# Two transformer layers with cross-attention and mixture-of-experts feed-forward blocks

A Trainium2 kernel in raw Bass, and a series of changes to it. Each change is traced through the code, then its result is given.

PE, ACT, DVE, Pool and SP run as separate programs, ordered with each other only by counting semaphores; PE, ACT and DVE share the eight PSUM banks in `ps`. The first cross-attention has one head; the second has eight, each walking 6404 keys as 17 chunks of three 126-key tiles. For each head after the first, row maxima of the scores are found one head ahead (`max_scores` on PE, `chunk_maxima` on DVE), while the current head's scores are exponentiated on ACT and accumulated by `attend1` into bank `B_ACC`, which DVE zeroes at the head's start. Queries and keys are kept as a rounded part and a residual, made by `q_hi`/`q_lo` and `k_hi`/`k_lo` from banks `B_KP` and `B_AUX`. Semaphores such as `max_scored`, `max_reduced`, `c_qproj`, `c_qlo` and `c_acczero` hand each bank from one engine to the next.

## The inputs

The reference program's inputs, by name, type and shape:

~~~text
x: float32 [1, 1024, 128]
ctx_768: float32 [1, 6404, 96]
L0_xattn_Wq: float32 [128, 128]
L0_xattn_bq: float32 [128]
L0_xattn_Wk: float32 [96, 128]
L0_xattn_bk: float32 [128]
L0_xattn_Wv: float32 [96, 128]
L0_xattn_bv: float32 [128]
L0_ffn_Wg: float32 [8, 128]
L0_ffn_ln_scale: float32 [8, 128]
L0_ffn_ln_bias: float32 [8, 128]
L0_ffn_W1: float32 [8, 128, 32]
L0_ffn_b1: float32 [8, 32]
L0_ffn_W2: float32 [8, 32, 128]
L0_ffn_b2: float32 [8, 128]
L1_xattn_Wq: float32 [128, 512]
L1_xattn_Wk: float32 [96, 512]
L1_xattn_Wv: float32 [96, 512]
L1_xattn_Wo: float32 [512, 128]
L1_xattn_bo: float32 [128]
L1_ffn_gw: float32 [128, 32]
L1_ffn_gb: float32 [32]
L1_ffn_w1: float32 [32, 128, 64]
L1_ffn_b1: float32 [32, 64]
L1_ffn_w3: float32 [32, 128, 64]
L1_ffn_b3: float32 [32, 64]
L1_ffn_w2: float32 [32, 64, 128]
L1_ffn_b2: float32 [32, 128]
L1_ffn_sw1: float32 [128, 128]
L1_ffn_sb1: float32 [128]
L1_ffn_sw3: float32 [128, 128]
L1_ffn_sb3: float32 [128]
L1_ffn_sw2: float32 [128, 128]
L1_ffn_sb2: float32 [128]
~~~

## The kernel

This version passes the check below. Parts that the changes do not touch are left out, as marked.

~~~python
from contextlib import ExitStack
import concourse.bass as bass
from concourse import mybir
F32 = mybir.dt.float32
F32R = mybir.dt.float32r
BF16 = mybir.dt.bfloat16
U32 = mybir.dt.uint32
ALU = mybir.AluOpType
ACT = mybir.ActivationFunctionType
AX = mybir.AxisListType.X
P = 128
TOK = 1024
TT = TOK // P
HALF = TOK // 2
D = 128
KEYS = 6404
CD = 96
KT = 126
TILES = 51
CH = 3
CHUNKS = TILES // CH
CK = CH * KT
PADDED = TILES * KT
PAD_AT = KEYS - (TILES - 1) * KT
HEADS = 8
HD = 64
E0, H0 = 8, 32
EG0 = P // H0
G0 = E0 // EG0
E1, H1 = 32, 64
G1 = E1 * H1 // P
GROUPS, TOPK, TOPG = 8, 4, 4
EPS = 1e-5
PAD_SCORE = -1e30
PAIR_W = 3 * P + 2
B_S, B_MX, B_KP, B_AUX, B_ACC = 0, 3, 5, 6, 7
Q_BANKS = (B_KP, B_AUX)
UNROLL = 3
TURNS = (CHUNKS - 2) // UNROLL
def build_program(nc, x, ctx_rows, ctx_t, a_wq, a_bq, a_wkt, a_bk, a_wv, a_bv,
                  f0_wgt, f0_scale, f0_bias, f0_w1, f0_b1, f0_w2, f0_b2,
                  c_wq_in, c_wk_in, c_wv_in, c_wo_in, c_bo_in,
                  f1_gw, f1_gb, f1_pairs, f1_b2, f1_sb2,
                  ident_in, iota_in, spread0_in, spread1_in, out_t):
    with ExitStack() as ctx:
        def sb(name, shape, dt=F32):
            return ctx.enter_context(nc.sbuf_tensor(name, shape, dt))
        def sem(name):
            return ctx.enter_context(nc.semaphore(name))
        def sems(name, n):
            return [sem(f"{name}{i}") for i in range(n)]
        v_dram = nc.dram_tensor("v_scratch", [TILES, KT, HEADS * HD], F32, kind="Internal").ap()
        ps = ctx.enter_context(nc.psum_tensor("ps", [P, 8, HALF], F32))
# ... lines 54 to 157 left out
        def over_ctx(*shape):
            n, at = 1, used[0]
            for m in shape:
                n *= m
            used[0] += n
            flat = ctx_mem[:, at:at + n]
            return flat.rearrange("p (a b) -> p a b", a=shape[0]) if len(shape) == 2 else flat
# ... lines 165 to 177 left out
        def f32(ap):
            return ap.bitcast(F32)
        def halves(ap):
            return ap.rearrange("p (a b) -> p a b", a=2)
        def cols(half):
            return slice(half * HALF, (half + 1) * HALF)
        def flat(ap):
            return ap.rearrange("p a b -> p (a b)")
        def tile_cols(t):
            return slice(t * P, (t + 1) * P)
        @block.sync
        def _(sp):
# ... lines 190 to 229 left out
            sp.wait_ge(c_qproj, 1)
            sp.dma_start(wq1[:, :], c_wq_in[1]).then_inc(c_wq, 16)
            sp.wait_ge(c_kp, CHUNKS)
            sp.dma_start(wk1[:, :], c_wk_in[1]).then_inc(c_wk, 16)
            def load_v(h):
                sp.wait_ge(c_vslot[CH - 1], h * CHUNKS + 1)
                sp.dma_start(v_tiles[:, bass.ds((h + 1) % 2, 1)].rearrange("p b n d -> p (b n) d"),
                             v_dram_v[bass.ds(h + 1, 1)].rearrange("h p n d -> (h p) n d")).then_inc(c_vload, 16)
            with sp.Fori(0, HEADS - 2) as h:
                load_v(h)
                sp.wait_ge(c_qproj, h + 2)
                sp.dma_start(wq1[:, :], c_wq_in[bass.ds(h + 2, 1)].rearrange("a p c -> p (a c)")).then_inc(c_wq, 16)
                sp.wait_ge(c_kp, (h + 2) * CHUNKS)
                sp.dma_start(wk1[:, :], c_wk_in[bass.ds(h + 2, 1)].rearrange("a p c -> p (a c)")).then_inc(c_wk, 16)
# ... lines 244 to 254 left out
            for half in range(2):
                sp.wait_ge(g_fin[half], 1)
                sp.dma_start(out_t[:, cols(half)], x3_t[:, cols(half)]).then_inc(g_store, 16)
            sp.wait_ge(g_store, 32)
        @block.gpsimd
        def _(pool):
# ... lines 261 to 280 left out
            pool.wait_ge(a_qhi, 1)
            pool.tensor_copy(q_shift[0:CD, :], f32(q_max[0:CD, :])).then_inc(a_qcopy, 1)
            pool.wait_ge(a_qcopy, 1)
            pool.tensor_copy(q_pad[0:CD, :], f32(q_max[0:CD, :])).then_inc(a_qcopy, 1)
            pool.wait_ge(a_qcopy, 2)
            pool.wait_ge(slot_keys[CH - 1], CHUNKS)
# ... lines 287 to 294 left out
            pool.wait_ge(c_rows, 4)
            def add(j, width, last_add, both1, first=False):
                pool.wait_ge(exped[2 * j], both1)
                if width == TOK:
                    pool.wait_ge(exped[2 * j + 1], both1)
                pool.wait_ge(c_padd[(j - 1) % CH], last_add)
                other = zero_col[0:KT, :].to_broadcast([KT, TOK]) if first else psum_pool[:, 0:width]
                pool.tensor_tensor(psum_pool[:, 0:width], other, probs[:, j, 0:width], ALU.add).then_inc(c_padd[j], 1)
            def add_chunk(k, h=None):
                k1 = pool.snap(k + 1)
                both1 = pool.snap(k + (CHUNKS + 1))
                if h is not None:
                    pool.wait_ge(c_sums, h)
                add(0, TOK, k, both1, first=h is not None)
                add(1, TOK, k1, both1)
                add(2, HALF, k1, both1)
# ... lines 311 to 322 left out
        def _(act):
            def std_of(n):
                if n == 0:
                    act.wait_ge(consts, 3)
                act.wait_ge(ln_var, n + 1)
                act.activation(std[:, :], mean_var[:, :, 1], ACT.Sqrt, bias=eps_col[:, :]).then_inc(ln_std, 1)
            def turned(n, dst):
                act.wait_ge(tr_psum, 2 * n + 1)
                act.copy(dst[:, 0:HALF], ps[:, 6, :]).then_inc(tr_act, 1)
            for q in range(CH):
                part = slice(q * CHUNKS, (q + 1) * CHUNKS)
# ... lines 334 to 339 left out
            act.wait_ge(in_wv, 16)
            act.copy(wv1_hi[:, :], wv1_f).then_inc(a_wvs, 1)
            act.wait_ge(a_qk, 2)
            act.copy(halves(q_max[0:CD + 1, :]), ps[0:CD + 1, 0:2, :]).then_inc(a_qhi, 1)
            def v_keys(n, j):
                act.copy(kslot[0:CD, j, :, :].rearrange("p a k -> p (a k)"),
                         f32(keys_hl[0:CD, bass.ds(n, 1), :, :]).rearrange("p n a k -> p (n a k)")
                         ).then_inc(a_vkeys[j], 1)
            def v_evac(j, k1, sixteen_k):
                act.wait_ge(a_vproj[j], k1)
                act.wait_ge(a_vout[j], sixteen_k)
                act.copy(v_stage[:, j, :], ps[0:KT, 4 + j, :]).then_inc(a_vevac[j], 1)
            act.wait_ge(a_clo, CH)
            for j in range(CH):
# ... lines 354 to 364 left out
            def exp0(jj, kv, kp):
                act.wait_ge(attended[jj], kp)
                for half in range(2):
                    u = 2 * jj + half
                    act.wait_ge(scored[u], kv)
                    act.activation(probs[:, jj, cols(half)], ps[0:KT, u % 3, :], ACT.Exp,
                                   scale=float(D) ** -0.5).then_inc(exped[u], 1)
# ... lines 372 to 379 left out
            act.wait_ge(attended[CH - 1], CHUNKS)
            act.copy(o0[:, 0:HALF], ps[0:CD + 1, 6, :]).then_inc(a_o, 1)
            std_of(1)
            turned(1, xn_t)
            std_of(2)
            turned(2, xn_t)
            act.wait_ge(f_biassb, 1)
            for n in range(2 * G0):
                g, half = n // 2, n % 2
                act.wait_ge(f_hid, n + 1)
                act.activation(hid0[:, g, cols(half)], ps[:, 2 + n, :], ACT.Gelu, bias=hb0[:, g:g + 1]).then_inc(f_gelu, 1)
                if n == 0:
                    act.wait_ge(f_maskt, 1)
                    act.copy(halves(mask_t), ps[0:E0, 0:2, :]).then_inc(f_masktsb, 1)
            std_of(3)
            turned(3, xn_t)
            def q_hi(n):
                act.wait_ge(c_qproj, n + 1)
                act.wait_ge(c_qcopy, 2 * n)
                act.copy(halves(q_max[:, :]), ps[:, B_KP:B_AUX + 1, :]).then_inc(c_qhi, 1)
            def q_moving(n, part):
                slot = act.snap(n % 2) if not isinstance(n, int) else n % 2
                if part == 0:
                    act.wait_ge(c_qhi, n + 1)
                    dst, src = q_shift2[0:HD, bass.ds(slot, 1), :], q_max[0:HD, :]
                else:
                    act.wait_ge(c_qlo, n + 1)
                    dst, src = q_all2[:, bass.ds(slot, 1), :], q_max[:, :]
                act.copy(dst.rearrange("p a t -> p (a t)"), f32(src)).then_inc(c_qcopy, 1)
            def k_hi(g, kn, slots_read):
                act.wait_ge(c_kp, kn)
                if slots_read is not None:
                    act.wait_ge(slot_keys[CH - 1], slots_read)
                act.copy(keys_hl[:, bass.ds(g * CH, CH), 0, :],
                         ps[:, B_KP, 0:CK].rearrange("p (n k) -> p n k", k=KT)).then_inc(c_khi, 1)
            def tile1(parity, at, jj, both1, both, k):
                act.wait_ge(attended[jj], both)
                act.copy(vslot[:, jj, 0:HD],
                         v_head[:, bass.ds(parity, 1), bass.ds(at, HD)].rearrange("p a d -> p (a d)")).then_inc(c_vslot[jj], 1)
                act.wait_ge(c_padd[jj], k)
                if jj == CH - 1:
                    act.wait_ge(c_dadd, k)
                for half in range(2):
                    u = 2 * jj + half
                    act.wait_ge(scored[u], both1)
                    act.activation(probs[:, jj, cols(half)], ps[0:KT, u % 3, :], ACT.Exp,
                                   scale=float(HD) ** -0.5).then_inc(exped[u], 1)
            def step(parity, g, k, nxt, last=False, q_of=None):
                both = act.snap(k + CHUNKS)
                both1 = act.snap(k + (CHUNKS + 1))
                at = act.snap(g * (CH * HD)) if not isinstance(g, int) else g * CH * HD
                if nxt and q_of is None:
                    k_hi(g, both1, both1)
                tile1(parity, at + HD, 1, both1, both, k)
                if nxt and q_of is not None:
                    k_hi(g, both1, both1)
                if q_of is not None:
                    q_moving(q_of, 0)
                tile1(parity, at + 2 * HD, 2, both1, both, k)
                if q_of is not None:
                    q_moving(q_of, 1)
                if not last:
                    tile1(parity, at + 3 * HD, 0, act.snap(k + (CHUNKS + 2)), both1, act.snap(k + 1))
            def acc_out(h):
                act.wait_ge(attended[CH - 1], (h + 1) * CHUNKS)
                act.wait_ge(c_out, 2 * h - 2)
                act.copy(acc_raw[:, :], ps[:, B_ACC, :]).then_inc(c_acc, 1)
            def head(h, prev, nxt):
                if nxt:
                    q_hi(h + 1)
                if prev:
                    acc_out(h)
                act.wait_ge(c_vload, 16 * h + 16)
                parity = act.snap(h % 2)
                k0 = act.snap(h * CHUNKS)
                tile1(parity, 0, 0, act.snap(k0 + (CHUNKS + 1)), act.snap(k0 + CHUNKS), k0)
                step(parity, 0, k0, nxt, q_of=h + 1 if nxt else None)
                with act.Fori(0, TURNS) as n:
                    for u in range(UNROLL):
                        g = act.snap(n * UNROLL + (u + 1))
                        step(parity, g, act.snap(k0 + g), nxt)
                step(parity, CHUNKS - 1, act.snap(k0 + (CHUNKS - 1)), nxt, last=True)
            q_hi(0)
# ... lines 463 to 476 left out
            act.wait_ge(g_cwt, 1)
            act.copy(halves(cw_t), ps[0:E1, 1:3, :]).then_inc(g_cwtsb, 1)
            def act_item(s, half, i1, i0):
                act.wait_ge(g_u[half], i1)
                act.wait_ge(g_h[half], i0)
                act.activation(silu[:, half, :], ps[:, half, :], ACT.Silu,
                               bias=pair_w[:, s, 3 * P:3 * P + 1]).then_inc(g_silu[half], 1)
# ... lines 484 to 494 left out
        def _(dve):
# ... lines 496 to 510 left out
            def turned(n, dst):
                dve.wait_ge(tr_psum, 2 * n + 2)
                dve.tensor_copy(dst[:, HALF:TOK], ps[:, 7, :]).then_inc(tr_dve, 1)
            dve.wait_ge(in_x, 32)
            dve.tensor_scalar(neg_ident[:, :], ident[:, :], -1.0, None, ALU.mult).then_inc(neg_ready, 1)
# ... lines 516 to 518 left out
            dve.wait_ge(a_q, 2)
            dve.tensor_scalar(halves(q0_t), ps[:, 3:5, :], bq0[:, :], None, ALU.add).then_inc(a_qsb, 1)
            for q in range(CH):
                part = slice(q * CHUNKS, (q + 1) * CHUNKS)
# ... lines 523 to 531 left out
            with dve.Fori(0, CHUNKS) as g:
                k1 = dve.snap(g + 1)
                for i in range(TT):
                    dve.wait_ge(max_scored[i], k1)
                    dve.tensor_reduce(chunk_max[:, i, bass.ds(g, 1)], ps[:, i % 4, 0:CK], AX,
                                      ALU.max).then_inc(max_reduced[i], 1)
            dve.wait_ge(max_reduced[TT - 1], CHUNKS)
            dve.tensor_reduce(row_max[:, :], chunk_max[:, :, :], AX, ALU.max).then_inc(max_found, 1)
            def fill0(n, j):
                dve.tensor_copy(kslot[0:CD + 1, j, :, :].rearrange("p a k -> p (a k)"),
                                f32(keys_hl[0:CD + 1, bass.ds(n, 1), :, :]).rearrange("p n a k -> p (n a k)")
                                ).then_inc(slot_keys[j], 1)
# ... lines 544 to 547 left out
            dve.wait_ge(tr_act, 1)
            dve.wait_ge(tr_dve, 1)
            dve.wait_ge(a_vevac[CH - 1], CHUNKS)
            dve.memset(ps[:, 6:8, :], 0.0).then_inc(a_acczero, 1)
# ... lines 552 to 602 left out
            for n in range(2 * G0):
                g, half = n // 2, n % 2
                dve.wait_ge(f_gelu, n + 1)
                dve.wait_ge(f_spread, n + 1)
                dve.tensor_tensor(hid0[:, g, cols(half)], ps[:, (6 + n) % 8, :], hid0[:, g, cols(half)],
                                  ALU.mult).then_inc(f_masked, 1)
            dve.wait_ge(f_out, 1)
            dve.tensor_tensor(x_tok[:, :, :], ps[:, 2:4, :].rearrange("p b (t d) -> p (b t) d", d=D), x_tok[:, :, :],
                              ALU.add).then_inc(f_x, 1)
            dve.wait_ge(f_x, 1)
            layernorm(3, x_tok, xn)
            turned(3, xn_t)
            dve.wait_ge(in_c, 80)
            def q_lo(n):
                dve.wait_ge(c_qhi, n + 1)
                dve.tensor_tensor(halves(q_max[HD:P, :]), ps[HD:P, B_KP:B_AUX + 1, :], halves(f32(q_max[HD:P, :])),
                                  ALU.subtract).then_inc(c_qlo, 1)
            def k_lo(g, kn):
                dve.wait_ge(c_khi, kn)
                dve.tensor_tensor(keys_hl[0:HD, bass.ds(g * CH, CH), 1, :],
                                  ps[0:HD, B_KP, 0:CK].rearrange("p (n k) -> p n k", k=KT),
                                  f32(keys_hl[0:HD, bass.ds(g * CH, CH), 0, :]), ALU.subtract).then_inc(c_klo, 1)
            def chunk_maxima(i, g, kn, banks):
                dve.wait_ge(max_scored[i], kn)
                dve.tensor_reduce(chunk_max[:, i, bass.ds(g, 1)], ps[:, banks[i % len(banks)], 0:CK], AX,
                                  ALU.max).then_inc(max_reduced[i], 1)
            def fill1(n, j):
                dve.tensor_copy(kslot[:, j, :, :].rearrange("p a k -> p (a k)"),
                                f32(keys_hl[:, bass.ds(n, 1), :, :]).rearrange("p n a k -> p (n a k)")
                                ).then_inc(slot_keys[j], 1)
            def add_output(h, part, banks):
                dve.wait_ge(c_out, 2 * h - 1 + part)
                for t in range(4 * part, 4 * part + 4):
                    ins = dve.scalar_tensor_tensor(out=x_tok[:, t, :], in0=ps[:, banks[part], tile_cols(t % 4)],
                                                   scalar=rden[:, t:t + 1], in1=x_tok[:, t, :],
                                                   op0=ALU.mult, op1=ALU.add)
                ins.then_inc(c_x, 1)
            def reciprocals(h):
                dve.wait_ge(c_sums, h)
                dve.wait_ge(c_x, 2 * h - 2)
                dve.reciprocal(rden[:, :], ps[:, B_AUX, 2 * P:2 * P + TT]).then_inc(c_rden, 1)
                dve.wait_ge(c_rden, h)
            def step(g, k, nxt, fill_at, output_of=None, first=False, banks=(3, 4, B_AUX), found=None):
                both1 = dve.snap(k + (CHUNKS + 1))
                if nxt:
                    both_kn = dve.snap(k + (2 * CHUNKS + 1))
                if fill_at is not None:
                    k2 = dve.snap(k + 2)
                for j in range(CH):
                    if fill_at is not None:
                        dve.wait_ge(scored[2 * j + 1], both1)
                        if j == 0:
                            dve.wait_ge(c_klo, k2)
                            dve.wait_ge(c_khi, k2)
                        fill1(fill_at + j, j)
                    if nxt and j == 0:
                        k_lo(g, both1)
                    if output_of is not None and j == 0:
                        reciprocals(output_of)
                    maxima = ((0, 1), (2, 3, 4), (5, 6, 7))[j]
                    for i in maxima:
                        if nxt:
                            chunk_maxima(i, g, both_kn, banks)
                    if output_of is not None and j:
                        add_output(output_of, j - 1, (B_AUX, B_AUX))
                    if j == CH - 1 and found is not None:
                        row_maxima(found)
                    if j == CH - 1:
                        dve.wait_ge(exped[2 * CH - 1], both1)
                        if first:
                            dve.tensor_copy(psum_dve, probs[:, CH - 1, HALF:TOK]).then_inc(c_dadd, 1)
                        else:
                            dve.wait_ge(c_dadd, k)
                            dve.tensor_tensor(psum_dve, psum_dve, probs[:, CH - 1, HALF:TOK], ALU.add).then_inc(c_dadd, 1)
            def copy_wo(h, prev_index):
                dve.wait_ge(c_out, 2 * h - 2)
                dve.tensor_copy(wo_slot[:, :], wo1[:, bass.ds(prev_index, 1), :].rearrange("p a d -> p (a d)")).then_inc(c_wo, 1)
            def row_maxima(h):
                dve.wait_ge(max_reduced[TT - 1], (h + 2) * CHUNKS)
                dve.tensor_reduce(row_max[:, :], chunk_max[:, :, :], AX, ALU.max).then_inc(max_found, 1)
            def head(h, prev, nxt):
                if not prev:
                    row_maxima(0)
                if prev:
                    copy_wo(h, h - 1)
                slot = dve.snap(h % 2) if prev else 0
                dve.wait_ge(max_row, h + 2)
                dve.tensor_tensor(q_shift2[HD:HD + TT, bass.ds(slot, 1), :].rearrange("p a (t c) -> p (a t) c", c=P),
                                  ps[HD:HD + TT, B_MX, 0:P].unsqueeze(1).to_broadcast([TT, TT, P]),
                                  diag[HD:HD + TT, :].unsqueeze(2).to_broadcast([TT, TT, P]), ALU.mult).then_inc(shifted, 1)
                if prev:
                    dve.wait_ge(c_acc, h)
                else:
                    dve.wait_ge(tr_dve, 4)
                dve.memset(ps[:, B_ACC, :], 0.0).then_inc(c_acczero, 1)
                if nxt:
                    q_lo(h + 1)
                k0 = dve.snap(h * CHUNKS)
                step(0, k0, nxt, CH, output_of=h if prev else None, first=True, banks=(3, 4))
                with dve.Fori(0, TURNS) as n:
                    for u in range(UNROLL):
                        g = dve.snap(n * UNROLL + (u + 1))
                        step(g, dve.snap(k0 + g), nxt, dve.snap(g * CH + CH))
                step(CHUNKS - 1, dve.snap(k0 + (CHUNKS - 1)), nxt, 0 if nxt else None, found=h + 1 if nxt else None)
            q_lo(0)
            with dve.Fori(0, CHUNKS) as g:
                k1 = dve.snap(g + 1)
                k_lo(g, k1)
                both1 = dve.snap(g + (CHUNKS + 1))
                for i in range(TT):
                    chunk_maxima(i, g, both1, (0, 1, 2, B_AUX))
            dve.wait_ge(c_rows, 4)
            dve.wait_ge(c_klo, CHUNKS)
            for j in range(CH):
                dve.wait_ge(scored[2 * j + 1], CHUNKS)
                fill1(j, j)
            for j in range(CH):
                dve.wait_ge(a_vout[j], 16 * CHUNKS)
            dve.tensor_tensor(x_tok[:, :, :], x_tok[:, :, :], bo1[:, :].unsqueeze(1).to_broadcast([P, TT, D]),
                              ALU.add).then_inc(c_bo, 1)
            dve.wait_ge(c_bo, 1)
            head(0, False, True)
            with dve.Fori(1, HEADS - 1) as h:
# ... lines 726 to 732 left out
            layernorm(4, x_tok, xn)
            turned(4, xn_t)
            turned(5, x3_t)
            steps = [0]
            def link(ins):
                steps[0] += 1
                ins.then_inc(g_step, 1)
                dve.wait_ge(g_step, steps[0])
            dve.wait_ge(g_logits, 1)
            logits = ps[:, 0, 0:TT * E1].rearrange("p (t e) -> p t e", e=E1)
            def over(col, *shape):
                return col.unsqueeze(len(shape)).to_broadcast([P, *shape])
# ... lines 745 to 790 left out
            def gated(s, half, i1, i0, shared=False):
                dve.wait_ge(g_silu[half], i1)
                dve.wait_ge(g_y[half], i0)
                ins = dve.scalar_tensor_tensor(out=hgate[:, half, :], in0=ps[:, 2 + half, :],
                                               scalar=pair_w[:, s, 3 * P + 1:3 * P + 2], in1=silu[:, half, :],
                                               op0=ALU.add, op1=ALU.mult)
                ins.then_inc(g_h[half], 1)
                if not shared:
                    dve.wait_ge(g_h[half], i1)
                    dve.wait_ge(g_gate[half], i1)
                    dve.tensor_tensor(hgate[:, half, :], ps[:, 4 + half, :], hgate[:, half, :],
                                      ALU.mult).then_inc(g_hg[half], 1)
# ... lines 803 to 812 left out
            for half in range(2):
                dve.wait_ge(g_y[half], G1 + 1)
                dve.scalar_tensor_tensor(out=x3_t[:, cols(half)], in0=ps[:, 6 + half, :], scalar=sb2[:, :],
                                         in1=x3_t[:, cols(half)], op0=ALU.add, op1=ALU.add).then_inc(g_fin[half], 1)
        @block.tensor
        def _(pe):
            def turn(n, src):
                for t in range(TT):
                    ins = pe.transpose(ps[:, 6 + t // 4, tile_cols(t % 4)], src[:, t, :], ident[:, :])
                    if t % 4 == 3:
                        ins.then_inc(tr_psum, 1)
            def turned(n):
                pe.wait_ge(tr_act, n + 1)
                pe.wait_ge(tr_dve, n + 1)
            pe.wait_ge(in_x, 32)
            pe.wait_ge(ln_out, 1)
# ... lines 829 to 831 left out
            for half in range(2):
                pe.matmul(ps[:, 3 + half, :], wq0[:, :], xn_t[:, cols(half)], start=True, stop=True).then_inc(a_q, 1)
            pe.wait_ge(a_qsb, 1)
            for half in range(2):
                pe.matmul(ps[0:CD + 1, half, :], wkt0[:, :], q0_t[:, cols(half)], start=True, stop=True).then_inc(a_qk, 1)
            pe.wait_ge(a_qhi, 1)
            pe.wait_ge(a_chi, CH)
# ... lines 839 to 841 left out
            with pe.Fori(0, CHUNKS) as g:
                k1 = pe.snap(g + 1)
                for i in range(TT):
                    pe.wait_ge(max_reduced[(i - 4) % TT], k1 if i >= 4 else g)
                    pe.matmul(ps[:, i % 4, 0:CK], q_max[0:CD + 1, tile_cols(i)],
                              keys_hl[0:CD + 1, bass.ds(g * CH, CH), 0, :], start=True, stop=True).then_inc(max_scored[i], 1)
# ... lines 848 to 862 left out
            def scores0(jj, kv, kp):
                pe.wait_ge(slot_keys[jj], kv)
                for half in range(2):
                    u = 2 * jj + half
                    pe.wait_ge(exped[(u + 3) % 6], kv if u >= 3 else kp)
                    s = ps[0:KT, u % 3, :]
                    pe.matmul(s, kslot[0:CD + 1, jj, 0, :], q_shift[0:CD + 1, cols(half)], start=True, stop=False)
                    pe.matmul(s, kslot[0:CD, jj, 0, :], q_all[0:CD, cols(half)], start=False, stop=False)
                    pe.matmul(s, kslot[0:CD + 1, jj, 1, :], q_pad[0:CD + 1, cols(half)], start=False,
                              stop=True).then_inc(scored[u], 1)
            def attend0(j, k1, k16):
                for half in range(2):
                    pe.wait_ge(exped[2 * j + half], k1)
                pe.wait_ge(a_cslot[j], k16)
                for half in range(2):
                    ins = pe.matmul(ps[0:CD + 1, 6 + half, :], vslot[:, j, 0:CD + 1], probs[:, j, cols(half)],
                                    start=False, stop=False, skip_group_check=True)
                ins.then_inc(attended[j], 1)
# ... lines 881 to 917 left out
            for n in range(2 * G0):
                g, half = n // 2, n % 2
                pe.matmul(ps[:, 2 + n, :], w1s[:, tile_cols(g)], xn_t[:, cols(half)], start=True, stop=True).then_inc(f_hid, 1)
            pe.wait_ge(f_mask, 1)
            for t in range(TT):
# ... lines 923 to 925 left out
            for n in range(2 * G0):
                g, half = n // 2, n % 2
                pe.matmul(ps[:, (6 + n) % 8, :], spread0[:, g, :], mask_t[:, cols(half)], start=True, stop=True).then_inc(f_spread, 1)
            pe.wait_ge(f_masked, 2 * G0)
            for t in range(TT):
                o = ps[:, 2 + t // 4, tile_cols(t % 4)]
                for g in range(G0):
                    pe.matmul(o, hid0[:, g, tile_cols(t)], w2_0[:, g, :], start=(g == 0), stop=False)
                ins = pe.matmul(o, mask_t[:, tile_cols(t)], b2_0[:, :], start=False, stop=True)
            ins.then_inc(f_out, 1)
            pe.wait_ge(ln_out, 4)
            turn(3, xn)
            turned(3)
            pe.wait_ge(in_c, 80)
            def q_proj(n):
                for half in range(2):
                    ins = pe.matmul(ps[:, Q_BANKS[half], :], wq1[:, :], xn_t[:, cols(half)], start=True, stop=True)
                ins.then_inc(c_qproj, 1)
            def k_proj(g, kb):
                pe.wait_ge(c_klo, kb)
                pe.matmul(ps[:, B_KP, 0:CK], wk1[:, :], ctx_f[:, bass.ds(g * CK, CK)], start=True, stop=True).then_inc(c_kp, 1)
            def max_scores(i, g, kn, both_kn, both_kb, banks):
                if i == 0:
                    pe.wait_ge(c_khi, kn)
                if i >= len(banks):
                    pe.wait_ge(max_reduced[i - len(banks)], both_kn)
                elif both_kb is not None:
                    last = [n for n in range(TT) if n % len(banks) == i][-1]
                    pe.wait_ge(max_reduced[last], both_kb)
                pe.matmul(ps[:, banks[i % len(banks)], 0:CK], q_max[:, tile_cols(i)],
                          keys_hl[:, bass.ds(g * CH, CH), 0, :], start=True, stop=True).then_inc(max_scored[i], 1)
            def scores1(jj, kv, kp, slot):
                pe.wait_ge(slot_keys[jj], kv)
                for half in range(2):
                    u = 2 * jj + half
                    pe.wait_ge(exped[(u + 3) % 6], kv if u >= 3 else kp)
                    s = ps[0:KT, u % 3, :]
                    pe.matmul(s, kslot[:, jj, 0, :], flat(q_all2[:, bass.ds(slot, 1), cols(half)]), start=True, stop=False)
                    pe.matmul(s, kslot[0:CD + 1, jj, 1, :], flat(q_shift2[:, bass.ds(slot, 1), cols(half)]), start=False,
                              stop=True).then_inc(scored[u], 1)
            def attend1(j, k1, both1):
                for half in range(2):
                    pe.wait_ge(exped[2 * j + half], both1)
                pe.wait_ge(c_vslot[j], k1)
                for half in range(2):
                    ins = pe.matmul(ps[half * HD:(half + 1) * HD, B_ACC, :], vslot[:, j, 0:HD],
                                    probs[:, j, cols(half)], start=False, stop=False, skip_group_check=True)
                ins.then_inc(attended[j], 1)
            def sum_rows(h):
                pe.wait_ge(c_total, h)
                for t in range(TT):
                    ins = pe.matmul(ps[:, B_AUX, 2 * P + t:2 * P + t + 1], psum_pool[:, tile_cols(t)], ones[0:KT, 0:1],
                                    start=True, stop=True)
                ins.then_inc(c_sums, 1)
            def project_out(h, part, bank, bias):
                if part == 0:
                    pe.wait_ge(c_acc, h)
                    pe.wait_ge(c_wo, h)
                    pe.wait_ge(c_rden, h)
                elif not bias:
                    pe.wait_ge(c_x, 2 * h - 1)
                rows = slice(part * HD, (part + 1) * HD)
                for u in range(4):
                    ins = pe.matmul(ps[:, bank, tile_cols(u)], acc_raw[rows, tile_cols(u)], wo_slot[rows, :],
                                    start=True, stop=True)
                ins.then_inc(c_out, 1)
            def step(slot, g, k, nxt, last=False, start_of=None, output_of=None, x_added=None, banks=(3, 4, B_AUX), tail=True):
                k1 = pe.snap(k + 1)
                both = pe.snap(k + CHUNKS)
                both1 = pe.snap(k + (CHUNKS + 1))
                if nxt:
                    both_kb = pe.snap(k + 2 * CHUNKS) if len(banks) > 2 else None
                    both_kn = pe.snap(k + (2 * CHUNKS + 1))
                    if start_of is None:
                        k_proj(g, both)
                def maxima(*which):
                    for i in which:
                        if nxt:
                            max_scores(i, g, both1, both_kn, both_kb, banks)
                scores1(1, both1, both, slot)
                if start_of is not None:
                    pe.wait_ge(c_acczero, start_of + 1)
                    if nxt:
                        pe.wait_ge(c_qlo, start_of + 2)
                        k_proj(g, both)
                if output_of is not None:
                    sum_rows(output_of)
                attend1(0, k1, both1)
                maxima(0, 1)
                scores1(2, both1, both, slot)
                if x_added is not None and nxt:
                    pe.wait_ge(c_x, x_added)
                maxima(2, 3)
                attend1(1, k1, both1)
                if output_of is not None:
                    project_out(output_of, 0, B_AUX, False)
                maxima(4)
                if not last:
                    scores1(0, pe.snap(k + (CHUNKS + 2)), both1, slot)
                maxima(5, 6)
                if tail:
                    attend1(2, k1, both1)
                if output_of is not None:
                    project_out(output_of, 1, B_AUX, False)
                maxima(7)
            def head(h, prev, nxt):
                if nxt:
                    pe.wait_ge(c_wq, 16 * h + 16)
                    pe.wait_ge(c_wk, 16 * h + 16)
                    pe.wait_ge(max_reduced[5 if prev else 7], (h + 2) * CHUNKS)
                    pe.wait_ge(c_klo, (h + 1) * CHUNKS)
                    q_proj(h + 1)
                pe.wait_ge(max_found, h + 2)
                pe.matmul(ps[HD:HD + TT, B_MX, 0:P], row_max[:, :], neg_ident[:, :], start=True, stop=True).then_inc(max_row, 1)
                k0 = pe.snap(h * CHUNKS)
                slot = 0
                if prev:
                    slot = pe.snap(h % 2)
                    attend1(CH - 1, k0, pe.snap(k0 + CHUNKS))
                both, both1 = pe.snap(k0 + CHUNKS), pe.snap(k0 + (CHUNKS + 1))
                pe.wait_ge(shifted, h + 2)
                pe.wait_ge(c_qcopy, 2 * h + 2)
                scores1(0, both1, both, slot)
                step(slot, 0, k0, nxt, start_of=h, output_of=h if prev else None, banks=(3, 4))
                x_added = pe.snap(2 * h) if prev else None
                with pe.Fori(0, TURNS) as n:
                    for u in range(UNROLL):
                        g = pe.snap(n * UNROLL + (u + 1))
                        step(slot, g, pe.snap(k0 + g), nxt, x_added=x_added)
                step(slot, CHUNKS - 1, pe.snap(k0 + (CHUNKS - 1)), nxt, last=True, tail=not nxt)
            q_proj(0)
            pe.wait_ge(c_qlo, 1)
            k_proj(0, 0)
            def first_maxima(g, k1, both0, both1, last):
                for i in range(TT):
                    max_scores(i, g, k1, both1, both0, (0, 1, 2, B_AUX))
                    if i == 3 and not last:
                        k_proj(g + 1, k1)
            with pe.Fori(0, CHUNKS - 1) as g:
                first_maxima(g, pe.snap(g + 1), pe.snap(g + CHUNKS), pe.snap(g + (CHUNKS + 1)), False)
            first_maxima(CHUNKS - 1, CHUNKS, 2 * CHUNKS - 1, 2 * CHUNKS, True)
            pe.wait_ge(c_rows, 4)
            head(0, False, True)
            with pe.Fori(1, HEADS - 1) as h:
                head(h, True, True)
            head(HEADS - 1, True, False)
            pe.wait_ge(c_x, 2 * HEADS - 2)
            sum_rows(HEADS)
# ... lines 1074 to 1080 left out
            for t in range(TT):
                o = ps[:, 0, t * E1:(t + 1) * E1]
                pe.matmul(o, xn_t[:, tile_cols(t)], gw[:, :], start=True, stop=False)
                ins = pe.matmul(o, ones[0:1, :], gb[:, :], start=False, stop=True)
            ins.then_inc(g_logits, 1)
# ... lines 1086 to 1094 left out
            def up(s, half, i, i0, w16, shared=False):
                pe.wait_ge(g_w[s], w16)
                pe.wait_ge(g_h[half], i0)
                xs = xn_t[:, cols(half)]
                pe.matmul(ps[:, half, :], pair_w[:, s, 0:P], xs, start=True, stop=True)
                pe.matmul(ps[:, 2 + half, :], pair_w[:, s, P:2 * P], xs, start=True, stop=True).then_inc(g_u[half], 1)
                if not shared:
                    pe.wait_ge(g_hg[half], i0)
                    pe.matmul(ps[:, 4 + half, :], spread1[:, bass.ds(i, 1), :].rearrange("p a c -> p (a c)"),
                              cw_3[:, cols(half)], start=True, stop=True).then_inc(g_gate[half], 1)
            def down(s, half, i1, shared=False):
                if shared:
                    pe.wait_ge(g_h[half], i1)
                else:
                    pe.wait_ge(g_hg[half], i1)
                pe.matmul(ps[:, 6 + half, :], pair_w[:, s, 2 * P:3 * P], hgate[:, half, :], start=False, stop=shared,
                          skip_group_check=True).then_inc(g_y[half], 1)
            def two_pairs(i, last):
                i0 = pe.snap(2 * i)
                i1 = pe.snap(2 * i + 1)
# ... lines 1115 to 1131 left out
def kernel(**inputs):
# ... lines 1133 to 1157 left out
    arrays = {
# ... lines 1159 to 1178 left out
        "c_bo": np.tile(a["L1_xattn_bo"], (P, 1)),
# ... lines 1180 to 1185 left out
        "iota": np.tile(np.arange(E1, dtype=np.float32), (P, 1)),
# ... lines 1187 to 1191 left out
    args = [nc.dram_tensor(n, v.shape, mybir.dt.from_np(v.dtype), kind="ExternalInput").ap() for n, v in arrays.items()]
    out_t = nc.dram_tensor("out_t", [D, TOK], F32, kind="ExternalOutput").ap()
# ... lines 1194 to 1197 left out
~~~

## The check

Each version is built for the chip and then run in the instruction-level simulator with its race detector on. The run must end, and the outputs must be finite and agree with the reference within bounds. A version can fail by a data race (a PSUM bank conflict among them), a semaphore race, a deadlock, NaN or inf, wrong values, a read of memory that it has not written, or a refusal by the build. The simulator fills memory that was never written with NaN and refuses most reads of bytes that still belong to an earlier tile.

## Change 1, to the kernel above

~~~diff
--- before.py
+++ after.py
@@ -33,7 +33,7 @@
 EPS = 1e-5
 PAD_SCORE = -1e30
 PAIR_W = 3 * P + 2
-B_S, B_MX, B_KP, B_AUX, B_ACC = 0, 3, 5, 6, 7
+B_S, B_MX, B_KP, B_ACC, B_AUX = 0, 3, 5, 6, 7
 Q_BANKS = (B_KP, B_AUX)
 UNROLL = 3
 TURNS = (CHUNKS - 2) // UNROLL
@@ -396,7 +396,7 @@
             def q_hi(n):
                 act.wait_ge(c_qproj, n + 1)
                 act.wait_ge(c_qcopy, 2 * n)
-                act.copy(halves(q_max[:, :]), ps[:, B_KP:B_AUX + 1, :]).then_inc(c_qhi, 1)
+                act.copy(halves(q_max[:, :]), ps[:, B_KP:B_AUX + 1:2, :]).then_inc(c_qhi, 1)
             def q_moving(n, part):
                 slot = act.snap(n % 2) if not isinstance(n, int) else n % 2
                 if part == 0:
@@ -615,7 +615,7 @@
             dve.wait_ge(in_c, 80)
             def q_lo(n):
                 dve.wait_ge(c_qhi, n + 1)
-                dve.tensor_tensor(halves(q_max[HD:P, :]), ps[HD:P, B_KP:B_AUX + 1, :], halves(f32(q_max[HD:P, :])),
+                dve.tensor_tensor(halves(q_max[HD:P, :]), ps[HD:P, B_KP:B_AUX + 1:2, :], halves(f32(q_max[HD:P, :])),
                                   ALU.subtract).then_inc(c_qlo, 1)
             def k_lo(g, kn):
                 dve.wait_ge(c_khi, kn)
@@ -642,7 +642,7 @@
                 dve.wait_ge(c_x, 2 * h - 2)
                 dve.reciprocal(rden[:, :], ps[:, B_AUX, 2 * P:2 * P + TT]).then_inc(c_rden, 1)
                 dve.wait_ge(c_rden, h)
-            def step(g, k, nxt, fill_at, output_of=None, first=False, banks=(3, 4, B_AUX), found=None):
+            def step(g, k, nxt, fill_at, output_of=None, first=False, banks=(3, 4, 7), found=None):
                 both1 = dve.snap(k + (CHUNKS + 1))
                 if nxt:
                     both_kn = dve.snap(k + (2 * CHUNKS + 1))
@@ -692,8 +692,6 @@
                                   diag[HD:HD + TT, :].unsqueeze(2).to_broadcast([TT, TT, P]), ALU.mult).then_inc(shifted, 1)
                 if prev:
                     dve.wait_ge(c_acc, h)
-                else:
-                    dve.wait_ge(tr_dve, 4)
                 dve.memset(ps[:, B_ACC, :], 0.0).then_inc(c_acczero, 1)
                 if nxt:
                     q_lo(h + 1)
@@ -710,7 +708,7 @@
                 k_lo(g, k1)
                 both1 = dve.snap(g + (CHUNKS + 1))
                 for i in range(TT):
-                    chunk_maxima(i, g, both1, (0, 1, 2, B_AUX))
+                    chunk_maxima(i, g, both1, (0, 1, 2, 7))
             dve.wait_ge(c_rows, 4)
             dve.wait_ge(c_klo, CHUNKS)
             for j in range(CH):
@@ -989,7 +987,7 @@
                     ins = pe.matmul(ps[:, bank, tile_cols(u)], acc_raw[rows, tile_cols(u)], wo_slot[rows, :],
                                     start=True, stop=True)
                 ins.then_inc(c_out, 1)
-            def step(slot, g, k, nxt, last=False, start_of=None, output_of=None, x_added=None, banks=(3, 4, B_AUX), tail=True):
+            def step(slot, g, k, nxt, last=False, start_of=None, output_of=None, x_added=None, banks=(3, 4, 7), tail=True):
                 k1 = pe.snap(k + 1)
                 both = pe.snap(k + CHUNKS)
                 both1 = pe.snap(k + (CHUNKS + 1))
@@ -1032,7 +1030,7 @@
                 if nxt:
                     pe.wait_ge(c_wq, 16 * h + 16)
                     pe.wait_ge(c_wk, 16 * h + 16)
-                    pe.wait_ge(max_reduced[5 if prev else 7], (h + 2) * CHUNKS)
+                    pe.wait_ge(max_reduced[5], (h + 2) * CHUNKS)
                     pe.wait_ge(c_klo, (h + 1) * CHUNKS)
                     q_proj(h + 1)
                 pe.wait_ge(max_found, h + 2)
@@ -1058,7 +1056,7 @@
             k_proj(0, 0)
             def first_maxima(g, k1, both0, both1, last):
                 for i in range(TT):
-                    max_scores(i, g, k1, both1, both0, (0, 1, 2, B_AUX))
+                    max_scores(i, g, k1, both1, both0, (0, 1, 2, 7))
                     if i == 3 and not last:
                         k_proj(g + 1, k1)
             with pe.Fori(0, CHUNKS - 1) as g:
~~~

The change swaps the numbers of B_ACC and B_AUX, rewrites the bank lists and q slices to match, drops the `tr_dve` wait before the accumulator memset, and makes every `head` with `nxt` set wait on `max_reduced[5]`. Two things are to be checked: whether the memset of bank 6 follows ACT's `turned(3)` read, and whether `q_proj(1)` writes bank 7 only after its last reduction in the `first_maxima` pass.

ACT's `turned(3, xn_t)` copies `ps[:, 6, :]` and raises `tr_act` to 4. PE's `turned(3)` waits for that 4 before `q_proj(0)`; `q_hi(0)` waits for `c_qproj`, and DVE's `q_lo(0)` waits for `c_qhi`. DVE reaches the memset of `B_ACC`, now bank 6, only after `q_lo(0)`, so the memset follows ACT's read.

Over `(0, 1, 2, 7)`, `banks[i % len(banks)]` puts i of 3 and 7 in bank 7. DVE's last read there is i of 7 in chunk 16, which raises `max_reduced[7]` to 34. `Q_BANKS` is (5, 7). Head 0 admits `q_proj(1)` once `max_reduced[5]` is 34, two reductions earlier. `c_klo` at 17 comes from `k_lo`, ahead of chunk 16's maxima, and `c_wq` and `c_wk` count loads released by `c_qproj` and `c_kp`.

So the second matmul of `q_proj(1)` writes bank 7 with nothing ordering it after DVE's reduction of i of 7. The Trainium skill's page "PSUM — Partial Sum Buffer" says the hardware does not arbitrate such a pair.

Verdict: it fails with a data race.

Result: the version failed with a data race.

~~~text
PsumBankConflict: PSUM bank conflict (core 0): PE WRITE(ps) and the earlier DVE READ(ps) both use PSUM bank 7, partitions 0-31, and nothing orders them: the earlier instruction is DVE instruction #499 and engine PE is only synchronized with DVE instructions through #497. Two engines may not access one 2048-byte PSUM bank within the same 32-partition quadrant at the same time, reads included and whether or not their bytes overlap (here partitions 0-127 on DVE and 0-127 on PE): the bank is one single-ported RAM per partition and the hardware does not arbitrate. On trn2 the NEFF runs to completion and NRT reports TRAINIUM_NC_ERROR_TYPE_PSUM_COLLISION (NRT_EXEC_COMPLETED_WITH_ERR, code 1004), a colliding read can return corrupted data and a colliding Activation or DVE write is mostly dropped; measured for every pairing of a PE write, an Activation read or write and a DVE read or write in one block, clean across quadrants and across banks. Order the two with a semaphore wait, or put them on different banks. (neuron-cc's scheduler fences such pairs, in a pass concourse does not run; Tile serializes the accesses to each PSUM bank.)
[cut]
~~~

## Change 2, to the kernel above

~~~diff
--- before.py
+++ after.py
@@ -1032,7 +1032,7 @@
                 if nxt:
                     pe.wait_ge(c_wq, 16 * h + 16)
                     pe.wait_ge(c_wk, 16 * h + 16)
-                    pe.wait_ge(max_reduced[5 if prev else 7], (h + 2) * CHUNKS)
+                    pe.wait_ge(max_reduced[5], (h + 2) * CHUNKS)
                     pe.wait_ge(c_klo, (h + 1) * CHUNKS)
                     q_proj(h + 1)
                 pe.wait_ge(max_found, h + 2)
~~~

The change makes the tensor engine's `head` wait on `max_reduced[5]` before `q_proj` for every head with `nxt` set, where head 0 waited on `max_reduced[7]`. Two things are to be checked: whether head 0's `q_proj(1)` writes B_AUX only after the last `chunk_maxima` read of that bank, and whether in later heads index 5 is the last maximum that `step` places in B_AUX.

`Q_BANKS = (B_KP, B_AUX)`, so the second matmul of `q_proj(1)` writes bank 6 on all 128 partitions. In the pass before head 0, `max_scores` and `chunk_maxima` index `(0, 1, 2, B_AUX)` by i modulo 4, which puts i of 3 and 7 in bank 6. Each `max_reduced[i]` counts 17 in the first attention and 34 after this pass. Head 0 asks for `max_reduced[5]` at 34, the sixth reduction of chunk 16; the eighth, i of 7, is the one that reads bank 6 last. `c_klo` at 17 is raised by `k_lo(g, k1)` before all eight, and PE's own `max_scores` for i of 7 waited only for `max_reduced[3]`. No wait covers that eighth reduction.

In later heads the preceding `step` used `banks=(3, 4, B_AUX)`. Of three banks, i of 2 and 5 take `B_AUX`, while 6 and 7 take banks 3 and 4, so index 5 is the last there and this place holds.

Head 0 is where it breaks: PE overwrites columns of bank 6 that DVE is still free to be reducing, a data race.

Verdict: it fails with a data race.

Result: the version failed with a data race.

~~~text
PsumBankConflict: PSUM bank conflict (core 0): PE WRITE(ps) and the earlier DVE READ(ps) both use PSUM bank 6, partitions 0-31, and nothing orders them: the earlier instruction is DVE instruction #499 and engine PE is only synchronized with DVE instructions through #497. Two engines may not access one 2048-byte PSUM bank within the same 32-partition quadrant at the same time, reads included and whether or not their bytes overlap (here partitions 0-127 on DVE and 0-127 on PE): the bank is one single-ported RAM per partition and the hardware does not arbitrate. On trn2 the NEFF runs to completion and NRT reports TRAINIUM_NC_ERROR_TYPE_PSUM_COLLISION (NRT_EXEC_COMPLETED_WITH_ERR, code 1004), a colliding read can return corrupted data and a colliding Activation or DVE write is mostly dropped; measured for every pairing of a PE write, an Activation read or write and a DVE read or write in one block, clean across quadrants and across banks. Order the two with a semaphore wait, or put them on different banks. (neuron-cc's scheduler fences such pairs, in a pass concourse does not run; Tile serializes the accesses to each PSUM bank.)
[cut]
~~~

## Change 3, to the kernel above

~~~diff
--- before.py
+++ after.py
@@ -428,11 +428,9 @@
                 both = act.snap(k + CHUNKS)
                 both1 = act.snap(k + (CHUNKS + 1))
                 at = act.snap(g * (CH * HD)) if not isinstance(g, int) else g * CH * HD
-                if nxt and q_of is None:
+                if nxt:
                     k_hi(g, both1, both1)
                 tile1(parity, at + HD, 1, both1, both, k)
-                if nxt and q_of is not None:
-                    k_hi(g, both1, both1)
                 if q_of is not None:
                     q_moving(q_of, 0)
                 tile1(parity, at + 2 * HD, 2, both1, both, k)
@@ -615,7 +613,7 @@
             dve.wait_ge(in_c, 80)
             def q_lo(n):
                 dve.wait_ge(c_qhi, n + 1)
-                dve.tensor_tensor(halves(q_max[HD:P, :]), ps[HD:P, B_KP:B_AUX + 1, :], halves(f32(q_max[HD:P, :])),
+                dve.tensor_tensor(halves(q_max[HD:P, :]), ps[HD:P, 3:5, :], halves(f32(q_max[HD:P, :])),
                                   ALU.subtract).then_inc(c_qlo, 1)
             def k_lo(g, kn):
                 dve.wait_ge(c_khi, kn)
~~~

The change calls `k_hi` before the first `tile1` in every ACT `step` with `nxt` set, and makes `q_lo` read banks 3 and 4 of `ps`. Two things are to be checked: whether `k_hi`'s waits on `c_kp` and `slot_keys` can be met before that `tile1` raises `exped`, and whether `q_lo` subtracts from the projection that `q_proj` wrote and `q_hi` copied.

In head h, ACT runs `tile1` for tile 0 before `step`, which raises `exped[0]` to 17h + 18. PE's `scores1(1, both1, both, slot)` needs that and `exped[5]` at 17h + 17 from the chunk before. `k_proj` then waits for `c_acczero` and `c_qlo`, which DVE raises after ACT's `acc_out` and `q_hi`, both ahead of `step`. So `c_kp` reaches 17h + 18 without the first `tile1` of `step`. `slot_keys[CH - 1]` is due at 17h + 18 too: 17 fills in the first attention, one before head 0 and 17 per earlier head. The early `k_hi` proceeds.

`q_proj` writes banks 5 and 6, and `q_hi` copies those into `q_max`. `q_lo` now subtracts that copy from banks 3 and 4. For head 0, bank 3 still holds the `f_out` sums of t from 4 to 7 and bank 4 the `f_hid` product for n of 2.

Rows 64 to 127 of `q_max` should hold a rounding residual; they hold unrelated data minus the query. `max_scores` and, through `q_moving`, `scores1` multiply all 128 rows by the keys, so the attention weights are wrong.

Verdict: it gives wrong values.

Result: the version gave wrong values.

~~~text
output 0 (1, 1024, 128): relative error 7.715e-01 (under 2e-2 is asked for); farthest at (0, 156, 57): -7.235528945922852 for -1.2915197610855103
~~~

## Change 4, to the kernel above

~~~diff
--- before.py
+++ after.py
@@ -692,8 +692,6 @@
                                   diag[HD:HD + TT, :].unsqueeze(2).to_broadcast([TT, TT, P]), ALU.mult).then_inc(shifted, 1)
                 if prev:
                     dve.wait_ge(c_acc, h)
-                else:
-                    dve.wait_ge(tr_dve, 4)
                 dve.memset(ps[:, B_ACC, :], 0.0).then_inc(c_acczero, 1)
                 if nxt:
                     q_lo(h + 1)
~~~

The change removes the vector engine's wait for `tr_dve` to reach 4 before head 0's memset of B_ACC. Two things are to be checked: whether the remaining waits order that memset after the `turned(3)` read of `ps[:, 7, :]`, and whether every other access to bank 7 is either finished before the memset or held until `c_acczero`.

DVE's `turned(3, xn_t)` reads `ps[:, 7, :]` and raises `tr_dve` to 4. PE's `turned(3)` has `pe.wait_ge(tr_dve, n + 1)`, also 4, ahead of `q_proj(0)`, which raises `c_qproj`. ACT's `q_hi(0)` waits for that and raises `c_qhi`, and DVE's `q_lo(0)` waits for `c_qhi` at 1. The memset comes later in DVE's program, so this chain already places it after the completed read.

PE's older writes to bank 7, the last being `turn(3, xn)`, stand before `q_proj(0)`, and the Trainium skill's page "TensorE: Matmul & The Clock Gate" says matmuls complete in program order. From there to the `c_acczero` wait PE writes other banks: `k_proj` 5, `first_maxima` 0, 1, 2 and 6, `q_proj` 5 and 6, `max_row` 3, `scores1` 0 to 2.

With `prev` false, head 0 skips the opening `attend1` and ACT's `acc_out`. The next access to bank 7 is `attend1(0, k1, both1)`, behind `pe.wait_ge(c_acczero, start_of + 1)`. The memset has the bank to itself.

Verdict: it passes the check.

Result: the version passed the check.
